# Weight-quantisation side schedule: pacing of the preparation steps, deeper output ring, later threshold step

A Trainium2 kernel in raw Bass for eight cores, reviewed for correctness before it was run.

## The reference

~~~python
import numpy as np
import jax
import jax.numpy as jnp
def _softmax(x, axis=-1):
    return jax.nn.softmax(x, axis=axis)
def _gelu(x):
    return jax.nn.gelu(x, approximate=True)
def _silu(x):
    return jax.nn.silu(x)
def _sigmoid(x):
    return jax.nn.sigmoid(x)
def _layernorm(x, axis=-1, eps=1e-5):
    m = jnp.mean(x, axis=axis, keepdims=True)
    v = jnp.var(x, axis=axis, keepdims=True)
    return (x - m) / jnp.sqrt(v + eps)
def _scatter_add(tgt, idx, src, axis=0):
    return tgt.at[idx].add(src)
def _segment_sum(src, seg, n):
    return jax.ops.segment_sum(src, seg, n)
kernel_name = 'mk_seq_postln_d1_jaxref_1024_fc5a3f'
def setup_inputs(seed: int = 0):
    np.random.seed(seed)
    _w = jnp.asarray
    def _L0_attn_setup():
        import jax, jax.numpy as jnp
        import numpy as np
        NUM_HEADS = 16
        key = jax.random.key(seed)
        ks = jax.random.split(key, 9)
        B, L, D = (8, 1024, 1024)
        H, dk, dv = (NUM_HEADS, 64, 64)
        s = 0.02
        return {'x': jax.random.normal(ks[0], (B, L, D), dtype=jnp.float32), 'Wq': jax.random.normal(ks[1], (D, H * dk), dtype=jnp.float32) * s, 'bq': jax.random.normal(ks[2], (H * dk,), dtype=jnp.float32) * s, 'Wk': jax.random.normal(ks[3], (D, H * dk), dtype=jnp.float32) * s, 'bk': jax.random.normal(ks[4], (H * dk,), dtype=jnp.float32) * s, 'Wv': jax.random.normal(ks[5], (D, H * dv), dtype=jnp.float32) * s, 'bv': jax.random.normal(ks[6], (H * dv,), dtype=jnp.float32) * s, 'Wo': jax.random.normal(ks[7], (H * dv, D), dtype=jnp.float32) * s, 'bo': jax.random.normal(ks[8], (D,), dtype=jnp.float32) * s}
    _L0_attn_in = _L0_attn_setup()
    def _L0_ffn_setup():
        import jax, jax.numpy as jnp
        import numpy as np
        EPS = 1e-05
        def _quantize(W):
            gamma = jnp.mean(jnp.abs(W))
            return jnp.clip(jnp.round(W / (gamma + EPS)), -1.0, 1.0)
        key = jax.random.key(seed)
        k_x, k_w1, k_b1, k_w2, k_b2 = jax.random.split(key, 5)
        n_embd = 1024
        d_ff = 4 * n_embd
        B, S = (4, 4096)
        bound1 = 1.0 / np.sqrt(n_embd)
        bound2 = 1.0 / np.sqrt(d_ff)
        x = jax.random.normal(k_x, (B, S, n_embd), dtype=jnp.float32)
        W1 = jax.random.uniform(k_w1, (d_ff, n_embd), jnp.float32, -bound1, bound1)
        b1 = jax.random.uniform(k_b1, (d_ff,), jnp.float32, -bound1, bound1)
        W2 = jax.random.uniform(k_w2, (n_embd, d_ff), jnp.float32, -bound2, bound2)
        b2 = jax.random.uniform(k_b2, (n_embd,), jnp.float32, -bound2, bound2)
        return {'x': x, 'W1': W1, 'b1': b1, 'W2': W2, 'b2': b2}
    _L0_ffn_in = _L0_ffn_setup()
    _d = {
        "L0_attn_x": _L0_attn_in["x"],
        "L0_attn_Wq": _L0_attn_in["Wq"],
        "L0_attn_bq": _L0_attn_in["bq"],
        "L0_attn_Wk": _L0_attn_in["Wk"],
        "L0_attn_bk": _L0_attn_in["bk"],
        "L0_attn_Wv": _L0_attn_in["Wv"],
        "L0_attn_bv": _L0_attn_in["bv"],
        "L0_attn_Wo": _L0_attn_in["Wo"],
        "L0_attn_bo": _L0_attn_in["bo"],
        "L0_ffn_W1": _L0_ffn_in["W1"],
        "L0_ffn_b1": _L0_ffn_in["b1"],
        "L0_ffn_W2": _L0_ffn_in["W2"],
        "L0_ffn_b2": _L0_ffn_in["b2"],
    }
    _x0 = _d["L0_attn_x"]
    _d["L0_attn_x"] = jax.random.normal(jax.random.fold_in(jax.random.key(seed), 1), (2, 8192, 1024), dtype=_x0.dtype)
    del _x0
    return _d
def reference(L0_attn_x, L0_attn_Wq, L0_attn_bq, L0_attn_Wk, L0_attn_bk, L0_attn_Wv, L0_attn_bv, L0_attn_Wo, L0_attn_bo, L0_ffn_W1, L0_ffn_b1, L0_ffn_W2, L0_ffn_b2):
    def _L0_attn_ref(x, Wq, bq, Wk, bk, Wv, bv, Wo, bo):
        import jax, jax.numpy as jnp
        import numpy as np
        NUM_HEADS = 16
        B, L, D = x.shape
        H = NUM_HEADS
        scale = 1.0 / jnp.sqrt(jnp.asarray(D, jnp.float32))
        Q = (x @ Wq + bq) * scale
        K = (x @ Wk + bk) * scale
        V = x @ Wv + bv
        dk = Q.shape[-1] // H
        dv = V.shape[-1] // H
        Qr = jnp.transpose(Q.reshape(B * H, dk, L), (0, 2, 1))
        Kr = K.reshape(B * H, dk, L)
        w = jnp.matmul(Qr, Kr)
        w = jax.nn.softmax(w.astype(jnp.float32), axis=-1).astype(w.dtype)
        Vr = jnp.transpose(V.reshape(B * H, dv, L), (0, 2, 1))
        a = jnp.matmul(w, Vr).reshape(B, L, D)
        return a @ Wo + bo
    def _L0_ffn_ref(x, W1, b1, W2, b2):
        import jax, jax.numpy as jnp
        import numpy as np
        EPS = 1e-05
        def _quantize(W):
            gamma = jnp.mean(jnp.abs(W))
            return jnp.clip(jnp.round(W / (gamma + EPS)), -1.0, 1.0)
        Wq1 = _quantize(W1)
        Wq2 = _quantize(W2)
        h = jax.nn.relu(jnp.einsum('bsd,fd->bsf', x, Wq1) + b1)
        out = jnp.einsum('bsf,df->bsd', h, Wq2) + b2
        return out
    x = L0_attn_x
    x = _layernorm(x + _L0_attn_ref(x, L0_attn_Wq, L0_attn_bq, L0_attn_Wk, L0_attn_bk, L0_attn_Wv, L0_attn_bv, L0_attn_Wo, L0_attn_bo), axis=-1)
    x = _layernorm(x + _L0_ffn_ref(x, L0_ffn_W1, L0_ffn_b1, L0_ffn_W2, L0_ffn_b2), axis=-1)
    return x
~~~

## The kernel before

This version passed the check below.

~~~python
import numpy as np
import concourse.bass as bass
import concourse.mybir as mybir
from concourse.bass_utils import run_bass_kernel_spmd
from contextlib import ExitStack
F32 = mybir.dt.float32
BF16 = mybir.dt.bfloat16
AF = mybir.ActivationFunctionType
ALU = mybir.AluOpType
AX = mybir.AxisListType
AP = bass.AP
NB = 4
NP = 8
STEPS = 64
HSTEPS = NP * STEPS
TOTAL = NB * HSTEPS
DRAIN = 3
PTR = 8
QR = 3
WR = 6
CR = 3
O_AT = 25
SOFT_SCALE = float(2.0 ** -10)
LN_EPS = 1e-5
QN = 4096 * 1024
RECS = 8
NORM_LAG = 3
LN_GAP = 13
def slots_of(group):
    return 64 if group[0] == "f2" else 16
def ffn_groups(h):
    return ([("o", h, t) for t in range(4)] + [("f1", h, i) for i in range(16)]
            + [("f2", h, i) for i in range(4)])
PRO = ([("k", 0, m) for m in range(4)] + [("q", 0, 0)] + [("v", 0, f) for f in range(4)])
HEADS = [[("q", 0, m) for m in range(1, 4)] + [("k", h, m) for h in range(1, 4) for m in range(4)]
         + [("v", h, f) for h in range(1, 4) for f in range(4)]
         + [("q", h, m) for h in range(1, 4) for m in range(4)]] + [ffn_groups(h) for h in range(3)]
ATT = [g for head in HEADS for g in head]
TAIL = ffn_groups(3)
GROUPS = PRO + ATT + TAIL
GIDX = {g: i for i, g in enumerate(GROUPS)}
NPRO, NATT = len(PRO), len(PRO) + len(ATT)
def value_units(s):
    out = []
    for p in ((s - 3) // STEPS - 1, (s - 3) // STEPS):
        r = s - STEPS * p
        if not (0 <= p < NB * NP and 5 <= r <= STEPS + 2):
            continue
        if r < 7:
            out += [(p, 0, r - 5), (p, 1, r - 5)]
        else:
            g, second = (r - 3) // 2, (r - 3) % 2
            out.append((p, g, (g + 1 + second) % 2))
    return out
def value_count(p, g):
    return 2 * (32 * p + g) + 2 + (g == 0)
def is_switch(group, k):
    return k % 8 == 4 if group[0] == "f2" else k == 8
def plan():
    at = {}
    for h in range(NB):
        need = sum(slots_of(g) for g in HEADS[h])
        first = HSTEPS * h + (O_AT if h else 1)
        rate = need / (HSTEPS - (O_AT + LN_GAP + 8 if h else 16)) + 0.03
        s, credit, free = first, 0.0, 0
        for g in HEADS[h]:
            G, n = GIDX[g], slots_of(g)
            if g == ("f1", h - 1, 0):
                free = max(free, s + LN_GAP)
            at[G] = []
            while len(at[G]) < n:
                r = s % STEPS
                top = 0 if r in (5, 6) else 3 if r in (3, 4) else 2
                credit = min(credit + rate, 4.0)
                k = 0
                while s >= free and k < top and credit >= 1 and len(at[G]) < n:
                    if len(at[G]) == n - 1 and r in (1, 2, 3):
                        break
                    if k > 0 and is_switch(g, len(at[G])):
                        break
                    at[G].append(s)
                    k += 1
                    credit -= 1
                if len(at[G]) == n:
                    free = s + 2
                s += 1
        assert s <= HSTEPS * (h + 1) - 2, (h, s)
    return at
FILL_AT = plan()
FILL = [0] * (TOTAL + DRAIN)
for steps in FILL_AT.values():
    for one in steps:
        FILL[one] += 1
ENDS = {FILL_AT[G][-1]: G for G in range(NPRO, NATT)}
def bank(G):
    if G < NPRO:
        return G % 3, G - 3
    if G < NATT:
        return 0, (G - 1 if G > NPRO else 6)
    i = G - NATT
    return i % 3, (G - 3 if i >= 3 else G - 1 if i == 0 else -1)
def side_plan():
    ends = set(ENDS)
    norm, prep = {}, {}
    def is_free(s, long):
        return not (s in norm or s in ends or s - 1 in ends or s + 1 in ends or long and s + 2 in ends
                    or s % STEPS in (1, 2, 3) or long and s % STEPS == 0)
    for p in range(NB * NP - 1):
        s = STEPS * (p + 1) + 4
        for k in range(RECS + 2):
            while not is_free(s, False):
                s += 1
            norm[s] = (p, k)
            s += 1
    s = 6
    for i in range(128):
        if i in (32, 64):
            s += 14
        while not is_free(s, i >= 64) or i >= 64 and s + 1 in norm:
            s += 1
        prep[s] = i
        s += 4
    return norm, prep
NORM, PREP = side_plan()
NORMED = {p: s for s, (p, k) in NORM.items() if k == RECS + 1}
assert all(NORMED[NP * h - 1] < HSTEPS * h + O_AT for h in range(1, NB))
THR_AT = {s: i // 32 for s, i in PREP.items() if i in (31, 63)}
QUANT_END = [next(s for s, i in PREP.items() if i == n) for n in (95, 127)]
def chunk_group(c):
    h, i = c // 48, c % 48
    if i < 16:
        return GIDX["f1", h, i], True
    return GIDX["f2", h, (i - 16) // 8], (i - 16) % 8 == 7
def chunk_inc(c):
    return sum(1 for k in range(c + 1) if not chunk_group(k)[1])
CHUNK_INC = [chunk_inc(c) for c in range(48 * NB)]
STAGED = [g for g in PRO + ATT if g[0] == "q" or (g[0] in "kv" and g[1] >= 1)]
SIDX = {g: i for i, g in enumerate(STAGED)}
def staged_count(n, ring):
    return sum(32 if STAGED[k][0] == "q" else 16 for k in range(n + 1) if k % ring == n % ring)
SR = 3
KV_AT = 22
def build_nc():
    nc = bass.Bass("TRN2", target_bir_lowering=False)
    def dram(name, shape, dtype=F32, kind="ExternalInput"):
        return nc.dram_tensor(name, shape, dtype, kind=kind)
    xh = dram("x", [2048, 1024])
    xth = dram("xT", [NB, 128, 4096])
    wh = {k: dram(n, [128, 8192]) for k, n in (("q", "Wq"), ("k", "Wk"), ("v", "Wv"), ("o", "Wo"))}
    bqh, bkh, boh, b2h = (dram(n, [1024]) for n in ("bq", "bk", "bo", "b2"))
    bvh, b1h = dram("bv", [128, 8]), dram("b1", [128, 32])
    w1h, w2h = dram("W1", [16, 128, 2048]), dram("W2", [16, 128, 2048])
    yh = dram("y", [2048, 1024], kind="ExternalOutput")
    wq1h = dram("wq1", [16, 128, 2048], BF16, "Internal")
    wq2h = dram("wq2", [16, 128, 2048], BF16, "Internal")
    qsh = dram("qs", [NB, 64, 8192], BF16, "Internal")
    ksh = dram("ks", [NB, 128, 4096], BF16, "Internal")
    vsh = dram("vs", [NB, 128, 4096], BF16, "Internal")
    gscrh = dram("gscr", [256], F32, "Internal")
    off = [16512]
    def alloc(name, shape, dtype):
        at = off[0]
        nbytes = shape[-1] * (2 if dtype == BF16 else 4)
        off[0] = at + ((nbytes + 31) // 32) * 32
        assert off[0] <= 229344, f"sbuf overflow at {name}: {off[0]}"
        return nc.alloc_sbuf_tensor_at(name, shape, dtype, offset=at)
    K = alloc("K", [128, 4096], BF16)
    V = alloc("V", [128, 8192], BF16)
    Q = alloc("Q", [128, QR * 1024], BF16)
    PT = alloc("PT", [128, PTR * 1024], BF16)
    o_sb = alloc("o_sb", [128, 1024], F32)
    rec = alloc("rec", [64, 1024], F32)
    A2 = alloc("A2", [128, 4096], BF16)
    x1 = alloc("x1", [128, 4096], F32)
    bo_bc = alloc("bo_bc", [128, 1024], F32)
    b2_bc = alloc("b2_bc", [128, 1024], F32)
    stg = alloc("stg", [128, SR * 1024], BF16)
    Wch = alloc("Wch", [128, CR * 1024], F32)
    tq = alloc("tq", [128, 1024], BF16)
    qout = alloc("qout", [128, 2048], BF16)
    b1c = alloc("b1c", [128, 32], F32)
    bvc = alloc("bvc", [128, 8], F32)
    gcol = alloc("gcol", [128, 64], F32)
    gacc = alloc("gacc", [128, 2], F32)
    grow = alloc("grow", [128, 128], F32)
    gsum = alloc("gsum", [128, 2], F32)
    thr = alloc("thr", [128, 4], F32)
    stats = alloc("stats", [128, 12], F32)
    mv = alloc("mv", [128, 8], F32)
    rstd = alloc("rstd", [128, 4], F32)
    vareps = alloc("vareps", [128, 1], F32)
    mhalf = alloc("mhalf", [128, 1], F32)
    warm = alloc("warm", [1, 16], F32)
    A0 = off[0]
    W = {"k": alloc("Wk_sb", [128, 8192], BF16), "v": alloc("Wv_sb", [128, 8192], BF16)}
    C0 = off[0]
    W["q"] = alloc("Wq_sb", [128, 8192], BF16)
    xT = [alloc(f"xT{i}", [128, 4096], BF16) for i in range(3)]
    bk_bc = alloc("bk_bc", [128, 1024], F32)
    bq_bc = alloc("bq_bc", [128, 1024], F32)
    off[0] = A0
    Wo = alloc("Wo_sb", [128, 8192], BF16)
    ring = [alloc(f"ring{i}", [128, 2048], BF16) for i in range(4)]
    assert off[0] == C0
    ring += [alloc(f"ring{i}", [128, 2048], BF16) for i in range(4, 6)]
    hT = alloc("hT", [128, 16384], BF16)
    x1T = alloc("x1T", [128, 4096], BF16)
    x1bf = [alloc(f"x1bf{i}", [128, 1024], BF16) for i in range(2)]
    with ExitStack() as es:
        E = es.enter_context
        psS = E(nc.psum_tensor("psS", [128, 2048], F32))
        psO = E(nc.psum_tensor("psO", [128, 1024], F32))
        psF = E(nc.psum_tensor("psF", [128, 1024], F32))
        def sem(name):
            return E(nc.semaphore(name))
        sW = {k: sem(f"sW{k}") for k in "kqvo"}
        sXT = [sem(f"sXT{i}") for i in range(3)]
        sBias, sBias2 = sem("sBias"), sem("sBias2")
        sStg = [sem(f"sStg{i}") for i in range(SR)]
        sQ = [sem(f"sQ{i}") for i in range(QR)]
        sK = [sem(f"sK{i}") for i in range(4)]
        sV = [sem(f"sV{i}") for i in range(4)]
        sRing = [sem(f"sRing{i}") for i in range(WR)]
        sWch = [sem(f"sWch{i}") for i in range(CR)]
        sQw = [sem(f"sQw{i}") for i in range(2)]
        sGs, sGr = sem("sGs"), sem("sGr")
        sX1 = [sem(f"sX1{i}") for i in range(4)]
        sY = [sem(f"sY{i}") for i in range(4)]
        sX1T = [sem(f"sX1T{i}") for i in range(2)]
        pS, pV, pF, pW, pX = sem("pS"), sem("pV"), sem("pF"), sem("pW"), sem("pX")
        aExp = sem("aExp")
        vInit, vEv, vO, vRec, vMul = sem("vInit"), sem("vEv"), sem("vO"), sem("vRec"), sem("vMul")
        vPrep, vGacc, vX1bf, vLn1, vY = sem("vPrep"), sem("vGacc"), sem("vX1bf"), sem("vLn1"), sem("vY")
        vMv, vOwn = sem("vMv"), sem("vOwn")
        gInit, gBo, gB2, gVar, gRstd = sem("gInit"), sem("gBo"), sem("gB2"), sem("gVar"), sem("gRstd")
        blk = E(nc.Block())
        def out_banks(G):
            i = bank(G)[0]
            if i == 0:
                return psF[:, 0:512], psF[:, 512:1024]
            at = (i - 1) * 1024
            return psS[:, at:at + 512], psS[:, at + 512:at + 1024]
        @blk.gpsimd
        def _(e):
            def load_xt(h):
                e.dma_start(xT[h % 3][:, :], AP(xth, h * 524288, [[4096, 128], [1, 4096]])
                            ).then_inc(sXT[h % 3], 16)
            def load_w(k):
                e.dma_start(W[k][:, :], wh[k].ap()[:, :]).then_inc(sW[k], 16)
            e.memset(mhalf[:, :], -0.5).then_inc(gInit, 1)
            load_xt(0)
            load_w("k")
            load_w("q")
            load_w("v")
            load_xt(1)
            load_xt(2)
            def load_x1(h, t):
                if h > 0:
                    e.wait_ge(sY[t], 16 * h)
                e.dma_start(x1[:, t * 1024:t * 1024 + 1024],
                            AP(xh, (h * 512 + t * 128) * 1024, [[1024, 128], [1, 1024]])).then_inc(sX1[t], 16)
            def add_bo(h, t):
                e.wait_ge(sX1[t], 16 * (h + 1))
                e.tensor_tensor(x1[:, t * 1024:t * 1024 + 1024], x1[:, t * 1024:t * 1024 + 1024],
                                bo_bc[:, :], ALU.add).then_inc(gBo, 1)
            def add_b2(h, t):
                e.wait_ge(vLn1, 4 * h + t + 1)
                e.tensor_tensor(x1[:, t * 1024:t * 1024 + 1024], x1[:, t * 1024:t * 1024 + 1024],
                                b2_bc[:, :], ALU.add).then_inc(gB2, 1)
            def inverse_std(t):
                inverse[0] += 1
                e.wait_ge(vMv, inverse[0])
                if inverse[0] > 1:
                    e.wait_ge(gRstd, inverse[0] - 1)
                e.tensor_scalar(vareps[:, :], mv[:, 2 * t + 1:2 * t + 2], LN_EPS, None, ALU.add).then_inc(gVar, 1)
                e.wait_ge(gVar, inverse[0])
                e.tensor_tensor(rstd[:, t:t + 1], vareps[:, :], mhalf[:, :], ALU.pow).then_inc(gRstd, 1)
            inverse = [0]
            e.wait_ge(gInit, 1)
            e.wait_ge(sBias2, 2 * 16)
            for s in range(TOTAL):
                if s in ENDS and GROUPS[ENDS[s]][0] == "o":
                    inverse_std(GROUPS[ENDS[s]][2])
                if s in ENDS and GROUPS[ENDS[s]][0] == "f2" and GROUPS[ENDS[s]][2] % 2 == 1:
                    inverse_std(GROUPS[ENDS[s]][2] - 1)
                    inverse_std(GROUPS[ENDS[s]][2])
                if s in ENDS:
                    kind, h, i = GROUPS[ENDS[s]]
                    if (kind, h, i) == ("q", 0, 3):
                        e.wait_ge(pF, ENDS[s] + 1)
                        load_xt(3)
                    if (kind, h, i) == ("k", 3, 3):
                        e.wait_ge(pF, ENDS[s] + 1)
                        e.dma_start(Wo[:, :], wh["o"].ap()[:, :]).then_inc(sW["o"], 16)
                        for t in range(4):
                            load_x1(0, t)
                        for t in range(4):
                            add_bo(0, t)
                    if kind == "o":
                        add_b2(h, i)
                    if kind == "f2" and i % 2 == 1:
                        load_x1(h + 1, i - 1)
                        load_x1(h + 1, i)
                        add_bo(h + 1, i - 1)
                        add_bo(h + 1, i)
            for t in range(4):
                inverse_std(t)
                add_b2(NB - 1, t)
            for t in range(4):
                inverse_std(t)
        @blk.sync
        def _(e):
            e.dma_start(bk_bc[:, :], AP(bkh, 0, [[0, 128], [1, 1024]])).then_inc(sBias, 16)
            e.dma_start(bq_bc[:, :], AP(bqh, 0, [[0, 128], [1, 1024]])).then_inc(sBias, 16)
            e.dma_start(bvc[:, :], bvh.ap()[:, :]).then_inc(sBias, 16)
            e.dma_start(b1c[:, :], b1h.ap()[:, :]).then_inc(sBias, 16)
            def store_stage(G):
                kind, h, m = GROUPS[G]
                e.wait_ge(vEv, 2 * G + 2)
                n = SIDX[kind, h, m]
                at = (n % SR) * 1024
                if kind == "v":
                    e.dma_start(AP(vsh, h * 524288 + m * 1024, [[4096, 128], [1, 1024]]),
                                stg[:, at:at + 1024]).then_inc(sStg[n % SR], 16)
                    return
                if kind == "k":
                    e.dma_start(AP(ksh, h * 524288 + m * 1024, [[4096, 128], [1, 1024]]),
                                stg[:, at:at + 1024]).then_inc(sStg[n % SR], 16)
                    return
                for par in range(2):
                    e.dma_start(AP(qsh, h * 524288 + (2 * m + par) * 1024, [[8192, 64], [1, 1024]]),
                                stg[64 * par:64 * par + 64, at:at + 1024]).then_inc(sStg[n % SR], 16)
            def load_q(p):
                h, j = p // NP, p % NP
                n = SIDX["q", h, j // 2]
                e.wait_ge(sStg[n % SR], staged_count(n, SR))
                if p >= QR:
                    e.wait_ge(pS, STEPS * (p - QR + 1))
                for par in range(2):
                    e.dma_start(Q[64 * par:64 * par + 64, (p % QR) * 1024:(p % QR) * 1024 + 1024],
                                AP(qsh, h * 524288 + j * 1024, [[8192, 64], [1, 1024]])).then_inc(sQ[p % QR], 16)
            def load_kv(h, m):
                p = NP * h - 1
                if m == 0:
                    for kind in "kv":
                        for i in range(4):
                            n = SIDX[kind, h, i]
                            e.wait_ge(sStg[n % SR], staged_count(n, SR))
                e.wait_ge(pS, STEPS * p + 16 * m + 16)
                e.dma_start(K[:, m * 1024:m * 1024 + 1024],
                            AP(ksh, h * 524288 + m * 1024, [[4096, 128], [1, 1024]])).then_inc(sK[m], 16)
                e.wait_ge(pV, value_count(p, 8 * m + 7))
                for j in (2 * m, 2 * m + 1):
                    e.dma_start(AP(V, j * 1024, [[8192, 128], [128, 8], [1, 64]]),
                                AP(vsh, h * 524288 + j * 64, [[4096, 128], [512, 8], [1, 64]])).then_inc(sV[m], 16)
            def load_chunk(c):
                if c >= WR:
                    G, ends = chunk_group(c - WR)
                    if ends:
                        e.wait_ge(pF, G + 1)
                    else:
                        e.wait_ge(pW, CHUNK_INC[c - WR])
                else:
                    e.wait_ge(pF, GIDX["q", 3, 3] + 1)
                i = c % 48
                if i < 16:
                    e.dma_start(ring[c % WR][:, :], AP(wq1h, i * 262144, [[2048, 128], [1, 2048]])
                                ).then_inc(sRing[c % WR], 16)
                else:
                    e.dma_start(ring[c % WR][:, :], AP(wq2h, (i % 16) * 262144, [[2048, 128], [1, 2048]])
                                ).then_inc(sRing[c % WR], 16)
            def prep_load(i):
                if i >= CR:
                    e.wait_ge(vPrep, i - CR + 1)
                src = w1h if i % 64 < 32 else w2h
                e.dma_start(Wch[:, (i % CR) * 1024:(i % CR) * 1024 + 1024],
                            AP(src, (i % 32 // 2) * 262144 + (i % 2) * 1024, [[2048, 128], [1, 1024]])
                            ).then_inc(sWch[i % CR], 16)
            def prep_store(i):
                e.wait_ge(vPrep, i + 1)
                dst = wq1h if i % 64 < 32 else wq2h
                e.dma_start(AP(dst, (i % 32 // 2) * 262144 + (i % 2) * 1024, [[2048, 128], [1, 1024]]),
                            qout[:, (i % 2) * 1024:(i % 2) * 1024 + 1024]).then_inc(sQw[i % 2], 16)
            def threshold(w):
                e.wait_ge(vGacc, w + 1)
                e.dma_start(AP(gscrh, 128 * w, [[1, 128], [1, 1]]), gacc[:, w:w + 1]).then_inc(sGs, 16)
                e.wait_ge(sGs, 16 * (w + 1))
                e.dma_start(grow[:, :], AP(gscrh, 128 * w, [[0, 128], [1, 128]])).then_inc(sGr, 16)
            def transpose_x1(h, t):
                e.wait_ge(vX1bf, 4 * h + t + 1)
                e.dma_start_transpose(AP(x1T, t * 128, [[4096, 128], [512, 8], [1, 128]]),
                                      x1bf[t % 2][:, :]).then_inc(sX1T[t % 2], 16)
            def store_y(h, t):
                e.wait_ge(vY, 4 * h + t + 1)
                e.dma_start(AP(yh, (h * 512 + t * 128) * 1024, [[1024, 128], [1, 1024]]),
                            x1[:, t * 1024:t * 1024 + 1024]).then_inc(sY[t], 16)
            store_stage(GIDX["q", 0, 0])
            load_q(0)
            load_q(1)
            e.wait_ge(pS, 1)
            e.dma_start(bo_bc[:, :], AP(boh, 0, [[0, 128], [1, 1024]])).then_inc(sBias2, 16)
            e.dma_start(b2_bc[:, :], AP(b2h, 0, [[0, 128], [1, 1024]])).then_inc(sBias2, 16)
            for i in range(CR):
                prep_load(i)
            chunk = 0
            for s in range(TOTAL):
                if s in ENDS:
                    G = ENDS[s]
                    kind, h, i = GROUPS[G]
                    if (kind, h, i) in SIDX:
                        store_stage(G)
                    if kind == "o":
                        transpose_x1(h, i)
                    if kind == "f2" and i % 2 == 1:
                        store_y(h, i - 1)
                        store_y(h, i)
                if s in PREP:
                    i = PREP[s]
                    if i + CR < 128:
                        prep_load(i + CR)
                    if i >= 64:
                        prep_store(i)
                if s in THR_AT:
                    threshold(THR_AT[s])
                if s % STEPS == 20 and 2 <= s // STEPS + 1 < NB * NP:
                    load_q(s // STEPS + 1)
                if (s - KV_AT) % 16 == 0 and KV_AT <= (s + STEPS) % HSTEPS < KV_AT + STEPS:
                    h = (s + STEPS) // HSTEPS
                    if 1 <= h < NB:
                        load_kv(h, ((s + STEPS) % HSTEPS - KV_AT) // 16)
                while chunk < 48 * NB:
                    if chunk >= WR:
                        G, ends = chunk_group(chunk - WR)
                        if G >= NATT:
                            break
                        i = (chunk - WR) % 48
                        last = FILL_AT[G][15 if i < 16 else (i - 16) % 8 * 8 + 7]
                    else:
                        last = ENDS_OF["q", 3, 3]
                    if max(last, QUANT_END[0 if chunk < 16 else 1]) > s:
                        break
                    if 16 <= chunk < 48:
                        e.wait_ge(sQw[0], 16 * 32)
                        e.wait_ge(sQw[1], 16 * 32)
                    elif chunk < 16:
                        e.wait_ge(sQw[0], 16 * 16)
                        e.wait_ge(sQw[1], 16 * 16)
                    load_chunk(chunk)
                    chunk += 1
            for t in range(4):
                transpose_x1(NB - 1, t)
            while chunk < 48 * NB:
                load_chunk(chunk)
                chunk += 1
            for t in range(4):
                store_y(NB - 1, t)
            for t in range(4):
                e.wait_ge(sY[t], 16 * NB)
        @blk.tensor
        def _(e):
            def group_wait(G, second):
                prev = bank(G)[1]
                if prev >= 0:
                    e.wait_ge(vEv, 2 * prev + 1 + second)
            def proj_operands(G, tile, kc, lo, hi):
                kind, h, i = GROUPS[G]
                w, x = W[kind], xT[h % 3]
                if kind == "v":
                    at = kc * 1024 + (2 * i + tile) * 128
                    return w[lo:hi, at:at + 128], x[lo:hi, kc * 512:kc * 512 + 512]
                at = kc * 1024 + tile * 512
                return x[lo:hi, kc * 512 + i * 128:kc * 512 + i * 128 + 128], w[lo:hi, at:at + 512]
            def out_operands(G, tile, m, lo, hi):
                t, at = GROUPS[G][2], m * 1024 + tile * 512
                return A2[lo:hi, m * 512 + t * 128:m * 512 + t * 128 + 128], Wo[lo:hi, at:at + 512]
            def ffn1_operands(G, tile, kc, lo, hi):
                _, h, i = GROUPS[G]
                at = tile * 1024 + kc * 128
                return ring[(48 * h + i) % WR][lo:hi, at:at + 128], x1T[lo:hi, kc * 512:kc * 512 + 512]
            def ffn2_operands(G, tile, oc, lo, hi):
                _, h, i = GROUPS[G]
                c = 48 * h + 16 + 8 * i + oc // 4
                at = oc * 512 + (i // 2 * 2 + tile) * 128
                return hT[lo:hi, at:at + 128], ring[c % WR][lo:hi, (oc % 4) * 512:(oc % 4) * 512 + 512]
            OPERANDS = {"k": proj_operands, "q": proj_operands, "v": proj_operands, "o": out_operands,
                        "f1": ffn1_operands, "f2": ffn2_operands}
            def group_inputs(G):
                kind, h, i = GROUPS[G]
                if kind in "kqv" and (i == 0 or G == NPRO):
                    e.wait_ge(sXT[h % 3], 16 * (h // 3 + 1))
                    e.wait_ge(sW[kind], 16)
                if kind == "o":
                    if i == 0:
                        e.wait_ge(sW["o"], 16)
                    e.wait_ge(vMul, 2 * (NP * h + 2 * i + 2))
                if kind == "f1":
                    if i == 0:
                        e.wait_ge(sX1T[0], 32 * (h + 1))
                        e.wait_ge(sX1T[1], 32 * (h + 1))
                    c = 48 * h + i
                    e.wait_ge(sRing[c % WR], 16 * (c // WR + 1))
                if kind == "f2" and i == 0:
                    e.wait_ge(vEv, 2 * G)
            def chunk_input(G, oc):
                _, h, i = GROUPS[G]
                c = 48 * h + 16 + 8 * i + oc // 4
                e.wait_ge(sRing[c % WR], 16 * (c // WR + 1))
            switches = [0]
            def filler_slots(G):
                kind = GROUPS[G][0]
                n = slots_of(GROUPS[G])
                X, Y = out_banks(G)
                def one(tile, kc, upper, out):
                    lo = 64 * upper
                    st, mv_ = OPERANDS[kind](G, tile, kc, lo, lo + 64)
                    first = k == 0
                    return e.matmul(out, st, mv_, start=first, stop=(k == n - 1), tile_position=(lo, 0))
                group_inputs(G)
                for k in range(n):
                    if kind == "f2":
                        c, u = k // 8, k % 8
                        kc, side = 4 * c + u % 4, (u // 4 + c) % 2
                        if u == 0:
                            chunk_input(G, kc)
                    else:
                        kc, side = k % 8, k // 8
                    if is_switch(GROUPS[G], k):
                        e.wait_ge(pX, switches[0])
                    if side == 0:
                        if k == 0:
                            group_wait(G, 0)
                        one(0, kc, 0, X)
                        if k == 0:
                            group_wait(G, 1)
                        last = one(1, kc, 1, Y)
                    else:
                        one(0, kc, 1, X)
                        last = one(1, kc, 0, Y)
                    if k == n - 1:
                        last.then_inc(pF, 1)
                    elif is_switch(GROUPS[G], k + 1):
                        switches[0] += 1
                        last.then_inc(pX, 1)
                    elif kind == "f2" and k % 8 == 7:
                        last.then_inc(pW, 1)
                    yield
            def whole_group(G):
                kind = GROUPS[G][0]
                n = slots_of(GROUPS[G]) // 2
                X, Y = out_banks(G)
                group_inputs(G)
                for kc in range(n):
                    if kind == "f2" and kc % 4 == 0:
                        chunk_input(G, kc)
                    for tile, out in enumerate((X, Y)):
                        if kc == 0:
                            group_wait(G, tile)
                        st, mv_ = OPERANDS[kind](G, tile, kc, 0, 128)
                        mm = e.matmul(out, st, mv_, start=(kc == 0), stop=(kc == n - 1))
                    if kc == n - 1:
                        mm.then_inc(pF, 1)
                    elif kind == "f2" and kc % 4 == 3:
                        mm.then_inc(pW, 1)
            def filler():
                for G in range(NPRO, NATT):
                    yield from filler_slots(G)
            def scores(s):
                p, r = s // STEPS, s % STEPS
                h, g, half = p // NP, r // 2, r % 2
                if r == 0:
                    e.wait_ge(sQ[p % QR], 32 * (p // QR + 1))
                if p % NP == 0 and h >= 1 and r % 16 == 0:
                    e.wait_ge(sK[r // 16], 16 * h)
                if s == 0:
                    e.wait_ge(vEv, 2 * NPRO)
                if s >= 2:
                    e.wait_ge(aExp, s - 1)
                at, q = (s % 2) * 1024, (p % QR) * 1024 + half * 512
                e.matmul(psS[:, at:at + 512], K[0:64, g * 128:g * 128 + 128], Q[0:64, q:q + 512],
                         start=True, stop=True, tile_position=(0, 0))
                e.matmul(psS[:, at + 512:at + 1024], K[64:128, g * 128:g * 128 + 128], Q[64:128, q:q + 512],
                         start=True, stop=True, tile_position=(64, 0)).then_inc(pS, 1)
            side_now, done_units = [0], [0]
            def values(p, g, side):
                h, m, fb = p // NP, g // 8, g % 8
                if g == 0 and side == 0:
                    if p >= 1:
                        e.wait_ge(vO, p)
                if p % NP == 0 and h >= 1 and fb == 0:
                    e.wait_ge(sV[m], 32 * h)
                if p == NB * NP - 1 and g >= 30:
                    e.wait_ge(aExp, STEPS * p + 2 * g + 2)
                if side != side_now[0]:
                    e.wait_ge(pV, done_units[0])
                    side_now[0] = side
                def one(half, odd, upper):
                    lo = 64 * upper
                    v = ((2 * m + odd) * 8 + fb) * 128
                    at = ((2 * g + half) % PTR) * 1024 + odd * 512
                    return e.matmul(psO[:, half * 512:half * 512 + 512],
                                    V[lo:lo + 64, v:v + 128], PT[lo:lo + 64, at:at + 512], start=(g == 0 and side == 0 and odd == 0),
                                    stop=(g == 31 and side == 1 and odd == 1), tile_position=(lo, 0))
                for odd in range(2):
                    one(0, odd, side)
                    last = one(1, odd, 1 - side)
                last.then_inc(pV, 1)
                done_units[0] += 1
            for G in range(NPRO):
                whole_group(G)
            fill = filler()
            for s in range(TOTAL + DRAIN):
                if s < TOTAL:
                    scores(s)
                for _ in range(FILL[s]):
                    next(fill)
                for p, g, side in value_units(s):
                    values(p, g, side)
            for _ in fill:
                pass
            for G in range(NATT, len(GROUPS)):
                whole_group(G)
        @blk.scalar
        def _(e):
            e.wait_ge(vInit, 1)
            e.activation(warm[0:1, 8:16], warm[0:1, 0:8], AF.Exp)
            for s in range(TOTAL):
                e.wait_ge(pS, s + 1)
                if s >= PTR:
                    e.wait_ge(pV, value_count((s - PTR) // STEPS, (s - PTR) % STEPS // 2))
                e.activation(PT[:, (s % PTR) * 1024:(s % PTR) * 1024 + 1024],
                             psS[:, (s % 2) * 1024:(s % 2) * 1024 + 1024], AF.Exp, scale=SOFT_SCALE
                             ).then_inc(aExp, 1)
        @blk.vector
        def _(e):
            own = [0]
            def done(ins):
                own[0] += 1
                ins.then_inc(vOwn, 1)
                e.wait_ge(vOwn, own[0])
            e.memset(warm[0:1, 0:8], 0.0).then_inc(vInit, 1)
            e.memset(AP(V, 64, [[8192, 128], [128, 64], [1, 64]]), 1.0)
            def evacuate(G):
                kind, h, i = GROUPS[G]
                X, Y = out_banks(G)
                e.wait_ge(pF, G + 1)
                for tile, ps in enumerate((X, Y)):
                    if kind in "kqv":
                        n, at = SIDX.get((kind, h, i)), i * 1024 + tile * 512
                        if n is None:
                            dst = (K[:, at:at + 512] if kind == "k" else
                                   AP(V, (2 * i + tile) * 128, [[8192, 128], [1024, 8], [1, 64]]))
                        else:
                            if n >= SR and tile == 0:
                                e.wait_ge(sStg[n % SR], staged_count(n - SR, SR))
                            dst = stg[:, (n % SR) * 1024 + tile * 512:(n % SR) * 1024 + tile * 512 + 512]
                        if kind == "v":
                            ins = e.tensor_scalar(dst, ps, bvc[:, 2 * i + tile:2 * i + tile + 1], None, ALU.add)
                        else:
                            bias = bk_bc if kind == "k" else bq_bc
                            ins = e.tensor_tensor(dst, ps, bias[:, tile * 512:tile * 512 + 512], ALU.add)
                    elif kind == "o":
                        if tile == 0:
                            e.wait_ge(gBo, 4 * h + i + 1)
                        at = i * 1024 + tile * 512
                        ins = e.tensor_tensor(x1[:, at:at + 512], ps, x1[:, at:at + 512], ALU.add)
                    elif kind == "f1":
                        oc = 2 * i + tile
                        ins = e.tensor_scalar(hT[:, oc * 512:oc * 512 + 512], ps, b1c[:, oc:oc + 1], 0.0,
                                              ALU.add, ALU.max)
                    else:
                        t = i // 2 * 2 + tile
                        if i % 2 == 0:
                            e.wait_ge(gB2, 4 * h + t + 1)
                        at = t * 1024 + (i % 2) * 512
                        ins = e.tensor_tensor(x1[:, at:at + 512], ps, x1[:, at:at + 512], ALU.add)
                    ins.then_inc(vEv, 1)
                if kind == "o":
                    moments(G, i)
                if kind == "f2" and i % 2 == 1:
                    moments(G, i - 1)
                    moments(G, i)
            def moments(G, t):
                e.wait_ge(vEv, 2 * G + 2)
                e.bn_stats(stats[:, 0:6], x1[:, t * 1024:t * 1024 + 512])
                done(e.bn_stats(stats[:, 6:12], x1[:, t * 1024 + 512:t * 1024 + 1024]))
                e.bn_aggr(mv[:, 2 * t:2 * t + 2], stats[:, :]).then_inc(vMv, 1)
                moved[0] += 1
                e.wait_ge(vMv, moved[0])
            moved, normed = [0], [0]
            def norm1(h, t):
                normed[0] += 1
                e.wait_ge(gRstd, normed[0])
                k = 2 * h + t // 2
                if k >= 1:
                    e.wait_ge(sX1T[t % 2], 16 * k)
                x = x1[:, t * 1024:t * 1024 + 1024]
                e.tensor_scalar(x1bf[t % 2][:, :], x, mv[:, 2 * t:2 * t + 1], rstd[:, t:t + 1],
                                ALU.subtract, ALU.mult).then_inc(vX1bf, 1)
                e.wait_ge(vX1bf, 4 * h + t + 1)
                e.tensor_scalar(x, x, mv[:, 2 * t:2 * t + 1], rstd[:, t:t + 1],
                                ALU.subtract, ALU.mult).then_inc(vLn1, 1)
            def norm2(h, t):
                normed[0] += 1
                e.wait_ge(gRstd, normed[0])
                x = x1[:, t * 1024:t * 1024 + 1024]
                e.tensor_scalar(x, x, mv[:, 2 * t:2 * t + 1], rstd[:, t:t + 1],
                                ALU.subtract, ALU.mult).then_inc(vY, 1)
            def normalize(G):
                kind, h, i = GROUPS[G]
                if kind == "o":
                    norm1(h, i)
                elif kind == "f2" and i % 2 == 1:
                    norm2(h, i - 1)
                    norm2(h, i)
            def prepare(i):
                c = (i % CR) * 1024
                q = (i % 2) * 1024
                e.wait_ge(sWch[i % CR], 16 * (i // CR + 1))
                if i < 64:
                    e.reduce_sum(gcol[:, i:i + 1], Wch[:, c:c + 1024], AX.X, apply_absolute_value=True
                                 ).then_inc(vPrep, 1)
                    if i % 32 == 31:
                        w = i // 32
                        e.wait_ge(vPrep, i + 1)
                        e.reduce_sum(gacc[:, w:w + 1], gcol[:, 32 * w:32 * w + 32], AX.X).then_inc(vGacc, 1)
                    return
                w = i % 64 // 32
                e.wait_ge(vPrep, i)
                if i >= 66:
                    e.wait_ge(sQw[i % 2], 16 * ((i - 64) // 2))
                done(e.tensor_scalar(tq[:, :], Wch[:, c:c + 1024], thr[:, 2 * w + 1:2 * w + 2], None, ALU.is_lt))
                e.scalar_tensor_tensor(qout[:, q:q + 1024], Wch[:, c:c + 1024], thr[:, 2 * w:2 * w + 1], tq[:, :],
                                       ALU.is_gt, ALU.subtract).then_inc(vPrep, 1)
            def threshold(w):
                e.wait_ge(sGr, 16 * (w + 1))
                done(e.reduce_sum(gsum[:, w:w + 1], grow[:, :], AX.X))
                c1, c2 = 0.5 / QN, 0.5 * LN_EPS
                e.tensor_scalar(thr[:, 2 * w:2 * w + 1], gsum[:, w:w + 1], c1, c2, ALU.mult, ALU.add)
                done(e.tensor_scalar(thr[:, 2 * w + 1:2 * w + 2], gsum[:, w:w + 1], -c1, -c2, ALU.mult, ALU.add))
            def take_sums(p):
                e.wait_ge(pV, STEPS * (p + 1))
                if p >= 1:
                    e.wait_ge(vMul, 2 * p)
                e.tensor_copy(o_sb[:, 0:512], psO[:, 0:512])
                e.tensor_copy(o_sb[:, 512:1024], psO[:, 512:1024]).then_inc(vO, 1)
            def invert(p, k):
                if k == 0:
                    e.wait_ge(vO, p + 1)
                c = k * (1024 // RECS)
                e.reciprocal(rec[:, c:c + 1024 // RECS], o_sb[64:128, c:c + 1024 // RECS]).then_inc(vRec, 1)
            def divide(p, par):
                if par == 0:
                    e.wait_ge(vRec, RECS * (p + 1))
                e.tensor_tensor(AP(A2, par * 64 * 4096 + (p % NP) * 64, [[4096, 64], [512, 8], [1, 64]]),
                                AP(o_sb, par, [[1024, 64], [2, 8], [16, 64]]),
                                AP(rec, par, [[1024, 64], [2, 8], [16, 64]]), ALU.mult).then_inc(vMul, 1)
            def normalize_queries(p, k):
                if k < RECS:
                    invert(p, k)
                else:
                    divide(p, k - RECS)
            e.wait_ge(sBias, 4 * 16)
            for G in range(NPRO):
                evacuate(G)
            thr_due = {}
            for s in range(TOTAL):
                p, r = s // STEPS - 1, s % STEPS
                if s in ENDS:
                    evacuate(ENDS[s])
                if s - NORM_LAG in ENDS:
                    normalize(ENDS[s - NORM_LAG])
                if r == 2 and p >= 0:
                    take_sums(p)
                if s in NORM:
                    normalize_queries(*NORM[s])
                if s in PREP:
                    prepare(PREP[s])
                    if s in THR_AT:
                        thr_due[s + 11] = THR_AT[s]
                if s in thr_due:
                    threshold(thr_due[s])
            p = NB * NP - 1
            take_sums(p)
            for k in range(RECS + 2):
                normalize_queries(p, k)
            for G in range(NATT, len(GROUPS)):
                evacuate(G)
                normalize(G)
    return nc
ENDS_OF = {GROUPS[G]: s for s, G in ENDS.items()}
def kernel(L0_attn_x, L0_attn_Wq, L0_attn_bq, L0_attn_Wk, L0_attn_bk,
           L0_attn_Wv, L0_attn_bv, L0_attn_Wo, L0_attn_bo,
           L0_ffn_W1, L0_ffn_b1, L0_ffn_W2, L0_ffn_b2):
    def f32(a):
        return np.ascontiguousarray(np.asarray(a, dtype=np.float32))
    def rows(w):
        return f32(f32(w).reshape(8, 128, 1024).transpose(1, 0, 2).reshape(128, 8192))
    x = f32(L0_attn_x).reshape(16384, 1024)
    com = dict(
        Wq=rows(L0_attn_Wq), Wk=rows(L0_attn_Wk), Wv=rows(L0_attn_Wv), Wo=rows(L0_attn_Wo),
        bq=f32(L0_attn_bq), bk=f32(L0_attn_bk), bo=f32(L0_attn_bo), b2=f32(L0_ffn_b2),
        bv=f32(f32(L0_attn_bv).reshape(8, 128).T), b1=f32(f32(L0_ffn_b1).reshape(32, 128).T),
        W1=f32(f32(L0_ffn_W1).reshape(16, 2, 128, 8, 128).transpose(0, 4, 1, 3, 2).reshape(16, 128, 2048)),
        W2=f32(f32(L0_ffn_W2).reshape(2, 512, 8, 4, 128).transpose(0, 2, 4, 3, 1).reshape(16, 128, 2048)),
    )
    nc = build_nc()
    in_maps = []
    for c in range(8):
        xc = x[c * 2048:(c + 1) * 2048]
        xt = xc.reshape(NB, 64, 8, 8, 128).transpose(0, 4, 3, 2, 1).reshape(NB, 128, 4096)
        in_maps.append(dict(com, x=f32(xc), xT=f32(xt)))
    res = run_bass_kernel_spmd(nc, in_maps, core_ids=list(range(8)))
    out = np.concatenate([np.asarray(r["y"], np.float32) for r in res.results], axis=0)
    return out.reshape(2, 8192, 1024)
~~~

## The change

The ternary quantisation of W1 and W2 runs as side work inside the attention steps, and this version spreads it more evenly. The two 14-step pauses around the threshold computation go away. The threshold is instead taken 30 steps after its partial sums are ready, and the heavier quantise steps are spaced six apart rather than four. The quantised output buffer grows from two slots to four, each with its own store semaphore, so that VectorE waits less for stores.

~~~diff
--- before.py
+++ after.py
@@ -18,8 +18,10 @@
 PTR = 8
 QR = 3
 WR = 6
 CR = 3
+OR = 4
+THR_LAG = 30
 O_AT = 25
 SOFT_SCALE = float(2.0 ** -10)
 LN_EPS = 1e-5
 QN = 4096 * 1024
@@ -113,14 +115,12 @@
             norm[s] = (p, k)
             s += 1
     s = 6
     for i in range(128):
-        if i in (32, 64):
-            s += 14
         while not is_free(s, i >= 64) or i >= 64 and s + 1 in norm:
             s += 1
         prep[s] = i
-        s += 4
+        s += 4 if i < 64 else 6
     return norm, prep
 NORM, PREP = side_plan()
 NORMED = {p: s for s, (p, k) in NORM.items() if k == RECS + 1}
 assert all(NORMED[NP * h - 1] < HSTEPS * h + O_AT for h in range(1, NB))
@@ -176,9 +176,9 @@
     b2_bc = alloc("b2_bc", [128, 1024], F32)
     stg = alloc("stg", [128, SR * 1024], BF16)
     Wch = alloc("Wch", [128, CR * 1024], F32)
     tq = alloc("tq", [128, 1024], BF16)
-    qout = alloc("qout", [128, 2048], BF16)
+    qout = alloc("qout", [128, OR * 1024], BF16)
     b1c = alloc("b1c", [128, 32], F32)
     bvc = alloc("bvc", [128, 8], F32)
     gcol = alloc("gcol", [128, 64], F32)
     gacc = alloc("gacc", [128, 2], F32)
@@ -205,8 +205,9 @@
     ring += [alloc(f"ring{i}", [128, 2048], BF16) for i in range(4, 6)]
     hT = alloc("hT", [128, 16384], BF16)
     x1T = alloc("x1T", [128, 4096], BF16)
     x1bf = [alloc(f"x1bf{i}", [128, 1024], BF16) for i in range(2)]
+    print('END',off[0],229344, A0)
     with ExitStack() as es:
         E = es.enter_context
         psS = E(nc.psum_tensor("psS", [128, 2048], F32))
         psO = E(nc.psum_tensor("psO", [128, 1024], F32))
@@ -221,9 +222,9 @@
         sK = [sem(f"sK{i}") for i in range(4)]
         sV = [sem(f"sV{i}") for i in range(4)]
         sRing = [sem(f"sRing{i}") for i in range(WR)]
         sWch = [sem(f"sWch{i}") for i in range(CR)]
-        sQw = [sem(f"sQw{i}") for i in range(2)]
+        sQw = [sem(f"sQw{i}") for i in range(OR)]
         sGs, sGr = sem("sGs"), sem("sGr")
         sX1 = [sem(f"sX1{i}") for i in range(4)]
         sY = [sem(f"sY{i}") for i in range(4)]
         sX1T = [sem(f"sX1T{i}") for i in range(2)]
@@ -379,9 +380,9 @@
             def prep_store(i):
                 e.wait_ge(vPrep, i + 1)
                 dst = wq1h if i % 64 < 32 else wq2h
                 e.dma_start(AP(dst, (i % 32 // 2) * 262144 + (i % 2) * 1024, [[2048, 128], [1, 1024]]),
-                            qout[:, (i % 2) * 1024:(i % 2) * 1024 + 1024]).then_inc(sQw[i % 2], 16)
+                            qout[:, (i % OR) * 1024:(i % OR) * 1024 + 1024]).then_inc(sQw[i % OR], 16)
             def threshold(w):
                 e.wait_ge(vGacc, w + 1)
                 e.dma_start(AP(gscrh, 128 * w, [[1, 128], [1, 1]]), gacc[:, w:w + 1]).then_inc(sGs, 16)
                 e.wait_ge(sGs, 16 * (w + 1))
@@ -439,13 +440,13 @@
                         last = ENDS_OF["q", 3, 3]
                     if max(last, QUANT_END[0 if chunk < 16 else 1]) > s:
                         break
                     if 16 <= chunk < 48:
-                        e.wait_ge(sQw[0], 16 * 32)
-                        e.wait_ge(sQw[1], 16 * 32)
+                        for i in range(OR):
+                            e.wait_ge(sQw[i], 16 * (64 // OR))
                     elif chunk < 16:
-                        e.wait_ge(sQw[0], 16 * 16)
-                        e.wait_ge(sQw[1], 16 * 16)
+                        for i in range(OR):
+                            e.wait_ge(sQw[i], 16 * (32 // OR))
                     load_chunk(chunk)
                     chunk += 1
             for t in range(4):
                 transpose_x1(NB - 1, t)
@@ -713,9 +714,9 @@
                     norm2(h, i - 1)
                     norm2(h, i)
             def prepare(i):
                 c = (i % CR) * 1024
-                q = (i % 2) * 1024
+                q = (i % OR) * 1024
                 e.wait_ge(sWch[i % CR], 16 * (i // CR + 1))
                 if i < 64:
                     e.reduce_sum(gcol[:, i:i + 1], Wch[:, c:c + 1024], AX.X, apply_absolute_value=True
                                  ).then_inc(vPrep, 1)
@@ -725,10 +726,10 @@
                         e.reduce_sum(gacc[:, w:w + 1], gcol[:, 32 * w:32 * w + 32], AX.X).then_inc(vGacc, 1)
                     return
                 w = i % 64 // 32
                 e.wait_ge(vPrep, i)
-                if i >= 66:
-                    e.wait_ge(sQw[i % 2], 16 * ((i - 64) // 2))
+                if i >= 64 + OR:
+                    e.wait_ge(sQw[i % OR], 16 * ((i - 64) // OR))
                 done(e.tensor_scalar(tq[:, :], Wch[:, c:c + 1024], thr[:, 2 * w + 1:2 * w + 2], None, ALU.is_lt))
                 e.scalar_tensor_tensor(qout[:, q:q + 1024], Wch[:, c:c + 1024], thr[:, 2 * w:2 * w + 1], tq[:, :],
                                        ALU.is_gt, ALU.subtract).then_inc(vPrep, 1)
             def threshold(w):
@@ -775,9 +776,9 @@
                     normalize_queries(*NORM[s])
                 if s in PREP:
                     prepare(PREP[s])
                     if s in THR_AT:
-                        thr_due[s + 11] = THR_AT[s]
+                        thr_due[s + THR_LAG] = THR_AT[s]
                 if s in thr_due:
                     threshold(thr_due[s])
             p = NB * NP - 1
             take_sums(p)
~~~

## The check

The check is the build for the chip, then a run in the instruction-level simulator with its race detector on. The run must end, and the outputs must be finite and agree with the reference within bounds. The ways it can end:

A. it passes
B. a data race: two accesses to the same memory (SBUF, PSUM or DRAM) that nothing orders, a PSUM bank conflict among them
C. a semaphore race: a wait that different increments can meet, or an increment or clear that is not ordered with a wait and can change what the wait sees
D. deadlock or hang: instructions wait on each other for ever, whether the build finds the cycle, the simulator stops, or the run times out
E. NaN or inf turns up in an output or on the way
F. wrong values: finite, but they differ from the reference by more than the check allows
G. a read of memory that was never written or still holds another tile's data, or an access out of bounds
H. the build refuses the kernel: no space, an operand or instruction that the hardware rules do not allow, or a check of the builder such as low-precision accumulation
I. the chip stops the program with an error

## The review, before the run

**SBUF space.** `qout` grows by 4096 bytes. The running offset reaches `A0` = 134528. The first overlay ends at 216448 and the second at 220544, under 229344. Both `C0` overlays still line up. Safe.

**qout ring.** The slot is `i % OR`. VectorE rewrites a slot after `e.wait_ge(sQw[i % OR], 16 * ((i - 64) // OR))`, so for i=68 it waits for store 64. The store waits `vPrep >= i + 1`. One store per semaphore is in flight, as the Trainium skill's DMA page advises. Totals are 8 stores per slot after i=95 and 16 after i=127, which match `32 // OR` and `64 // OR`. Safe.

**Thresholds.** Under the new plan i=31 falls at step 165 and i=63 at step 345, so `threshold` runs at 195 and 375. Its first users are i=64 (step 353) and i=96 (after 620). `grow` is reloaded only after `vGacc >= 2`, which VectorE raises after reading the first `grow`. `thr` columns 2 and 3 are disjoint from the columns then being read. Safe.

**tq, Wch, gacc.** These are still ordered by `vPrep`, `sWch` and `vGacc`; the counts are unchanged.

**Schedule against consumers (least trusted).** SyncE may load chunk 0 only when `max(last, QUANT_END[0 if chunk < 16 else 1]) > s` is false. `QUANT_END[0]` is the step of i=95. Nothing asserts that this comes before PE needs the chunk.

Consumer side, from `plan()`:
- Head 0 fillers end at 13, 25, 38, ..., 479, 492, so `ENDS_OF["q",3,3]` = 492.
- Head 1 starts at 537 with rate 1.266, and the four "o" groups end at 549, 562, 574 and 588.
- `LN_GAP` makes `("f1",0,0)` start at 589+13 = 602 and end at 612.
- At step 602 PE therefore executes `e.wait_ge(sRing[c % WR], 16 * (c // WR + 1))` for c=0.

Producer side, from `side_plan()`:
- The blocked steps are the norm runs (for example 388–400, 452–464, 516–525, 580–592), residues 0–3, and two steps before to one step after each end.
- i=63 is at 345 and i=64 at 353.
- With `s += 4 if i < 64 else 6`, i=68 is at 378 and i=69 at 405.
- i=75 is at 442, i=76 at 469, i=82 at 506 and i=83 at 526.
- i=90 is at 570, i=91 at 593, i=92 at 599 and i=93 at 605.
- Step 611 is blocked by the end at 612, so i=94 is at 614 and i=95 at 620.

So `QUANT_END[0]` = 620, while PE needs the chunk at 602 and VectorE needs that group finished at 612. The same count on the old pacing puts i=95 at 568, well ahead of 602.

The late load is not merely a stall:
- PE stops at step 602 waiting for `sRing[0]`.
- VectorE reaches step 612 and calls `evacuate` for `("f1",0,0)`, which does `e.wait_ge(pF, G + 1)`. PE never raises that count.
- VectorE therefore never runs `prepare(94)` at 614 or `prepare(95)` at 620.
- SyncE at step 614 calls `prep_load(97)`, which waits `vPrep >= 95`. It never reaches step 620, where `load_chunk(0)` is allowed.

The cycle is PE → SyncE → VectorE → PE. ScalarE and GpSimd then starve behind it.

The second bound looks wrong too. At about eight quantise steps per 64, i=127 lands near step 870. The first `f2` group, which needs W2 chunks, starts near 800.

**Numerics.** The quantisation arithmetic is unchanged. The added `print` is harmless.

Chances: A 4%, B 1%, C 1%, D 91%, E 0.5%, F 1%, G 0.5%, H 1%, I 0%.

Forecast: D

## The result

The version deadlocked.

~~~text
DeadlockException: Deadlock detected!
simulate(): machine quiescent with 5 timeline(s) still parked — deadlock:
  core 0 I-144: parked on SemWait { wait: SyncWait { sync_type: semaphore, id: 164, ant_name: Some("vMv"), wait_mode: sem_ge_imm, wait_value: Some(5), wait_reg: None }, receive_overhead_ns: 8 }
  core 0 I-25118: parked on SemWait { wait: SyncWait { sync_type: semaphore, id: 148, ant_name: Some("pS"), wait_mode: sem_ge_imm, wait_value: Some(604), wait_reg: None }, receive_overhead_ns: 4 }
  core 0 I-30160: parked on SemWait { wait: SyncWait { sync_type: semaphore, id: 150, ant_name: Some("pF"), wait_mode: sem_ge_imm, wait_value: Some(53), wait_reg: None }, receive_overhead_ns: 11 }
  core 0 I-7932: parked on SemWait { wait: SyncWait { sync_type: semaphore, id: 123, ant_name: Some("sRing0"), wait_mode: sem_ge_imm, wait_value: Some(16), wait_reg: None }, receive_overhead_ns: 12 }
  core 0 I-797: parked on SemWait { wait: SyncWait { sync_type: semaphore, id: 159, ant_name: Some("vPrep"), wait_mode: sem_ge_imm, wait_value: Some(95), wait_reg: None }, receive_overhead_ns: 0 }
  Core 0: SP waits for DVE, DVE waits for PE, PE waits for SP.
  Core 0: SP is stuck at I-797 (EventSemaphore, just before kernel.py:377): vPrep (Sem159) is 94 and must be >= 95. DVE I-30168 (TensorScalarPtr, kernel.py:733) would add 1, but comes 8 instructions after I-30160, where DVE is stuck; 33 more instructions would add to it.
  Core 0: DVE is stuck at I-30160 (EventSemaphore, just before kernel.py:669): pF (Sem150) is 52 and must be >= 53. PE I-8042 (Matmult, kernel.py:518) would add 1, but comes 110 instructions after I-7932, where PE is stuck; 91 more instructions would add to it.
  Core 0: PE is stuck at I-7932 (EventSemaphore, just before kernel.py:518): sRing0 (Sem123) is 0 and must be >= 16. SP I-810 (DMACopy, kernel.py:368) would add 16, but comes 13 instructions after I-797, where SP is stuck; 31 more instructions would add to it.
  Core 0: PL is stuck at I-144 (EventSemaphore, just before kernel.py:276): vMv (Sem164) is 4 and must be >= 5. DVE I-30497 (BNStatsAggregate, kernel.py:687) would add 1, but comes 337 instructions after I-30160, where DVE is stuck; 27 more instructions would add to it.
  Core 0: ACT is stuck at I-25118 (EventSemaphore, just before kernel.py:631): pS (Sem148) is 603 and must be >= 604. PE I-7946 (Matmult, kernel.py:582) would add 1, but comes 14 instructions after I-7932, where PE is stuck; 1444 more instructions would add to it.
~~~

## The repair

A later version passed the same check. Against the failing version:

~~~diff
--- before.py
+++ after.py
@@ -125,7 +125,7 @@
 NORMED = {p: s for s, (p, k) in NORM.items() if k == RECS + 1}
 assert all(NORMED[NP * h - 1] < HSTEPS * h + O_AT for h in range(1, NB))
 THR_AT = {s: i // 32 for s, i in PREP.items() if i in (31, 63)}
-QUANT_END = [next(s for s, i in PREP.items() if i == n) for n in (95, 127)]
+QUANT_AT = {i - 64: s for s, i in PREP.items() if i >= 64}
 def chunk_group(c):
     h, i = c // 48, c % 48
     if i < 16:
@@ -438,14 +438,10 @@
                         last = FILL_AT[G][15 if i < 16 else (i - 16) % 8 * 8 + 7]
                     else:
                         last = ENDS_OF["q", 3, 3]
-                    if max(last, QUANT_END[0 if chunk < 16 else 1]) > s:
+                    if max(last, QUANT_AT[2 * chunk + 1] if chunk < 32 else 0) > s:
                         break
-                    if 16 <= chunk < 48:
-                        for i in range(OR):
-                            e.wait_ge(sQw[i], 16 * (64 // OR))
-                    elif chunk < 16:
-                        for i in range(OR):
-                            e.wait_ge(sQw[i], 16 * (32 // OR))
+                    for n in (2 * chunk, 2 * chunk + 1) if chunk < 32 else ():
+                        e.wait_ge(sQw[n % OR], 16 * (n // OR + 1))
                     load_chunk(chunk)
                     chunk += 1
             for t in range(4):
~~~

## Why

**The fault.** `QUANT_END` opens the weight-chunk loads only after whole halves of the quantisation. SyncE skips chunk 0 while `max(last, QUANT_END[0 if chunk < 16 else 1]) > s`, where `QUANT_END[0]` is the step of item 95, the last W1 item. The change `s += 4 if i < 64 else 6` adds two nominal steps to each of the 31 gaps between items 64 and 95, 62 in all. Dropping the two 14-step pauses returns only 28. No line compares the result with the step at which PE needs chunk 0.

By the review's count, item 94 now falls at step 614 and item 95 at step 620. `("f1", 0, 0)` starts at 602 and ends at 612. The tool's numbers fit.

**Waiters and holders, each in its own stream.**

- PE: it has issued `scores(602)`, since `pS` is 603. The fillers of that step then begin `("f1", 0, 0)`, whose `group_inputs` waits for `sRing0` to reach 16. The matmuls that finish the group and raise `pF` come later.
- VectorE: `evacuate` of that group waits for `pF` >= 53. The group is number 52: nine in `PRO`, 39 in head 0, four "o" groups, then this one. Eight instructions later comes the increment that takes `vPrep` to 95. That distance is two evacuations, three waits, the compare, its `vOwn` wait, then the `scalar_tensor_tensor` of `prepare(94)`.
- SyncE: at item 94 it runs `prep_load(97)`, which waits for `vPrep` >= 95. The load that raises `sRing0` comes 13 instructions later. That matches the rest of items 94 and 95, the four `sQw` waits, the `pF` wait in `load_chunk(0)` and the DMA.

So PE waits for SyncE, SyncE for VectorE, and VectorE for PE. ScalarE (`pS`) and GpSimd (`vMv`) only starve behind them. Removing the `prep_load` wait alone would not help: the load of chunk 0 also needs all 32 W1 stores. The last two of those need `prepare(94)` and `prepare(95)`, which lie behind the same `evacuate`.

**The repair.** `QUANT_AT` holds one step per quantised half-chunk. Chunk `c` of the first 32 is gated by `QUANT_AT[2 * chunk + 1]`, and it is built from items 64+2c and 65+2c, exactly those halves. Chunk 0 therefore depends on items 64 and 65, placed before step 378, so its gate becomes `last`, step 492.

The wait `16 * (n // OR + 1)` on `sQw[n % OR]` is the completion of store `n` itself. VectorE rewrites a slot only after its previous store, so no later store can fill that count. Later chunks reread rows that SyncE has already waited for.

This is a cure: a false dependency on unrelated chunks is removed, and each load still waits for its own data.

The pacing, `THR_LAG`, the four-slot `qout` and the `print` stay, so a later version passes with all of them. The pacing moved the gate too far, but reverting it was not needed.

**Not settled.** The `QUANT_END[1]` gate on W2 (item 127 near 870, first use near 800) would, by the review's estimate, also have been late; not run. The repaired margin for chunk 31, which needs item 127, is not shown, and no assertion guards it.

## On a chip

It would hang a chip as well: the three in-order instruction streams wait on semaphores that nothing else can raise, and the Trainium skill's page "Debugging Trainium Hangs" lists an unsatisfiable set of semaphore waits as a cause of hangs. This rests on the code and that page; no chip run is shown.

## The review in hindsight

The review was right in letter and mechanism. The deciding step was to place producer and consumer on the same step axis: "`QUANT_END[0]` = 620, while PE needs the chunk at 602 and VectorE needs that group finished at 612."

It then asked whether the late load was only a stall, and showed that VectorE's `evacuate` stands in front of `prepare(94)`. It also named the exact wait, `prep_load(97)` on `vPrep >= 95`. The tool reports that wait, the same three-engine cycle, and a `pS` value that places PE at step 602.

One thin spot: the old position of item 95, step 568, is given without its working. The earlier version's pass agrees with it, and the forecast does not depend on it.

## What to carry to other kernels

When side work in a statically scheduled kernel is paced differently, recompute the step of its last item and compare it with the first step that consumes the result. If the consumer stalls, check whether the producer's engine has, before the producing instruction, one that waits for something the consumer does after its stalled wait; if so, lateness is a deadlock and not a delay. Gate each load on the pieces it reads, as the repair does per chunk, not on the end of a whole batch.
